# A change to a kernel

A Trainium2 kernel in raw Bass. Each change is traced through the code before it is run; then its result is given, and at the end why.

## The inputs

The reference program's inputs, by name, type and shape:

~~~text
x: float32 [64, 128, 128]
ctx_512: float32 [64, 120, 64]
L0_xattn_Wq: float32 [128, 128]
L0_xattn_Wkv: float32 [256, 64]
L0_xattn_Wo: float32 [128, 128]
L0_ffn_Wr: float32 [8, 128]
L0_ffn_br: float32 [8]
L0_ffn_W1: float32 [8, 512, 128]
L0_ffn_b1: float32 [8, 512]
L0_ffn_W2: float32 [8, 128, 512]
L0_ffn_b2: float32 [8, 128]
L1_xattn_ln1_g: float32 [128]
L1_xattn_ln1_b: float32 [128]
L1_xattn_ln2_g: float32 [128]
L1_xattn_ln2_b: float32 [128]
L1_xattn_a1_wq: float32 [16, 128, 32]
L1_xattn_a1_wk: float32 [16, 128, 32]
L1_xattn_a1_wv: float32 [16, 128, 32]
L1_xattn_a1_li1_w: float32 [512, 128]
L1_xattn_a1_li1_b: float32 [128]
L1_xattn_a1_lnx_g: float32 [128]
L1_xattn_a1_lnx_b: float32 [128]
L1_xattn_a1_lny_g: float32 [128]
L1_xattn_a1_lny_b: float32 [128]
L1_xattn_a1_ln3_g: float32 [128]
L1_xattn_a1_ln3_b: float32 [128]
L1_xattn_a1_li2_w: float32 [128, 512]
L1_xattn_a1_li2_b: float32 [512]
L1_xattn_a1_li3_w: float32 [512, 128]
L1_xattn_a1_li3_b: float32 [128]
L1_xattn_a2_wq: float32 [16, 128, 32]
L1_xattn_a2_wk: float32 [16, 64, 32]
L1_xattn_a2_wv: float32 [16, 64, 32]
L1_xattn_a2_li1_w: float32 [512, 128]
L1_xattn_a2_li1_b: float32 [128]
L1_xattn_a2_lnx_g: float32 [128]
L1_xattn_a2_lnx_b: float32 [128]
L1_xattn_a2_lny_g: float32 [64]
L1_xattn_a2_lny_b: float32 [64]
L1_xattn_a2_ln3_g: float32 [128]
L1_xattn_a2_ln3_b: float32 [128]
L1_xattn_a2_li2_w: float32 [128, 512]
L1_xattn_a2_li2_b: float32 [512]
L1_xattn_a2_li3_w: float32 [512, 128]
L1_xattn_a2_li3_b: float32 [128]
L1_ffn_router_w: float32 [128, 64]
L1_ffn_w1: float32 [64, 128, 128]
L1_ffn_w2: float32 [64, 64, 128]
~~~

## The kernel

This version passes the check below. Parts that the changes do not touch are left out, as marked.

~~~python
import concourse.bass as bass
from concourse import mybir
from contextlib import ExitStack
F32 = mybir.dt.float32
BF16 = mybir.dt.bfloat16
I32 = mybir.dt.int32
U32 = mybir.dt.uint32
ALU = mybir.AluOpType
ACT = mybir.ActivationFunctionType
AX = mybir.AxisListType
P = 128
TOK = 128
CTX = 120
LAT = 64
HEADS = 16
NG = 4
D0 = 8
# ... lines 18 to 23 stand in the diff
class Unit:
    def __init__(self, base, i, per, r):
        self.base, self.i, self.per, self.r = base, i, per, r
# ... lines 27 to 30 left out
def build_program(nc, t, out, NB=64):
# ... lines 32 to 45 left out
    with ctx:
        def sb(name, shape, dt=F32):
            return ctx.enter_context(nc.sbuf_tensor(name, shape, dt))
        def sem(name):
            return ctx.enter_context(nc.semaphore(name))
# ... lines 51 to 59 left out
        cst = sb("cst", [P, CST_WIDTH])
        cst_i = sb("cst_i", [P, CSTI_WIDTH], I32)
        ident = cst[:, 0:128]
        ones32 = cst[:, 128:160]
        iota64 = cst[:, 160:224]
        slot0 = cst[:, 224:232]
        kmask = cst[:, 232:236]
# ... lines 67 to 72 stand in the diff
        ltri = sb("ltri", [P, P], BF16)
        onesb = sb("onesb", [P, P], BF16)
        zeros = sb("zeros", [P, P])
        wqT0 = sb("wqT0", [P, P])
        wkvT0 = sb("wkvT0", [LAT, 2 * P])
        woT0 = sb("woT0", [P, P])
# ... lines 79 to 87 stand in the diff
        qT = sb("qT", [P, 2, 512])
        kT = sb("kT", [P, 512])
        kbd = sb("kbd", [P, NG, 512])
        vS = sb("vS", [P, 2, 512])
# ... lines 92 to 95 left out
        den = sb("den", [P, 2, HEADS])
        rd = sb("rd", [P, HEADS])
        rdx = sb("rdx", [P, 512])
        rS = sb("rS", [P, 512])
        oT = sb("oT", [P, 2, 512])
# ... lines 101 to 107 stand in the diff
        shared = sb("shared", [P, 1024])
        xxb = shared[:, 0:512].rearrange("p (u d) -> p u d", d=P)
# ... lines 110 to 117 left out
        z3T = sb("z3T", [P, P])
        xnS = sb("xnS", [P, 2, P])
        xnT = sb("xnT", [P, P])
# ... lines 121 to 161 left out
        etile, stile, btile = (rS[0:1, at:at + TILES0] for at in (0, P, 2 * P))
        etile_i = sb("etile_i", [1, TILES0], I32)
        base_i = sb("base_i", [1, TILES0], I32)
        kT2 = pTm
        pTb = kbd
# ... lines 167 to 173 stand in the diff
        cb = [vS[:, 0, :], vS[:, 1, :], oT[:, 0, :], oT[:, 1, :]]
        poS = pT[:, 0, :].rearrange("p (b d) -> p b d", d=P)
# ... lines 176 to 180 left out
        core = ctx.enter_context(nc.psum_tensor("core", [P, 4, 512], F32))
        bank = [core[:, i, :] for i in range(4)]
        bank += [ctx.enter_context(nc.psum_tensor(f"bank{i}", [P, 512], F32)) for i in range(4, 8)]
        sbank, tbank = bank[0:2], bank[2:4]
        obank, dbank = bank[4], bank[5]
        m0, m1 = bank[6], bank[7]
        s_const = sem("s_const")
        s_load0 = sem("s_load0")
        s_load = sem("s_load")
        s_x = [sem("s_x_first"), sem("s_x_rest")]
        s_ffnw = sem("s_ffnw")
        s_made = sem("s_made")
        s_init = sem("s_init")
        s_c0 = sem("s_c0")
        s_prep = sem("s_prep")
        s_prep_pe = sem("s_prep_pe")
        s_q, s_k, s_v = sem("s_q"), sem("s_k"), sem("s_v")
        s_kd = [sem(f"s_kd{g}") for g in range(NG)]
        s_s = sem("s_s")
        s_max = sem("s_max")
        s_exp = sem("s_exp")
# ... lines 202 to 206 left out
        s_r = sem("s_r")
        s_rs = sem("s_rs")
# ... lines 209 to 215 stand in the diff
        s_cvar, s_crstd = sem("s_cvar"), sem("s_crstd")
        s_z, s_c = sem("s_z"), sem("s_c")
        s_ht = sem("s_ht")
        s_zT = sem("s_zT")
        s_qps, s_kps, s_vps = sem("s_qps"), sem("s_kps"), sem("s_vps")
# ... lines 221 to 226 left out
        s_z3, s_z3t, s_z3T = sem("s_z3"), sem("s_z3t"), sem("s_z3T")
# ... lines 228 to 231 left out
        s_xn, s_xnt, s_xnT = sem("s_xn"), sem("s_xnt"), sem("s_xnT")
# ... lines 233 to 263 left out
        N_LOADS = 2 * 17
        FIRST = min(8, NB // 2)
        NINIT = -(-(SLOTS0 // P) // P) + 2
        class Work:
# ... lines 268 to 274 left out
            def n(self, each, k=0):
                return self.i * (self.per * each) + ((self.base + self.off) * each + k)
            def l(self, each, k=0):
                return self.i * (self.per * each) + (self.off * each + k)
            def b(self, each, k=0):
                return self.i * (2 * each) + (self.first * each + k)
            def gb(self, each, k=0):
                return self.i * (2 * each) + ((self.base + self.first) * each + k)
# ... lines 283 to 297 left out
        def pipeline_b(eng, half):
# ... lines 299 to 302 left out
            def fixed(p):
                def at(d):
                    q = p + d
                    if 2 <= q < 2 * NB - 2:
                        return seq(0, q + 2)
                    ends = {-2: (0, 0, 0), 0: (1, 1, 0), 2 * NB - 1: (2 * NB - 2, NB - 2, 1),
                            2 * NB + 1: (2 * NB - 1, NB - 1, 1)}
                    return Work(0, 4, *ends[q], NB) if q in ends else None
# ... lines 311 to 336 left out
        def _(sp):
            x_v = t["x"].rearrange("b s d -> s b d")
            c_v = t["ctx"].rearrange("b s d -> s b d")
            sp.dma_start(cst[:, :], t["cst"]).then_inc(s_const, 16)
# ... lines 341 to 351 left out
            def load_layer1():
                for a in range(2):
                    for n, dst in (("wq", wq), ("wk", wk), ("wv", wv), ("li1", li1), ("li2", li2),
                                   ("li3", li3), ("b2c", b2c)):
                        rows = LAT if (a == 1 and n in ("wk", "wv")) else P
                        sp.dma_start(dst[a][0:rows, :], t[f"{n}{a}"]).then_inc(s_load, 16)
                    for n, dst in (("li1b", li1b), ("li3b", li3b), ("g_ln", g_ln), ("b_ln", b_ln)):
                        sp.dma_start(dst[a][:, :], t[f"{n}{a}"].partition_broadcast(P)).then_inc(s_load, 16)
                    for k, n in enumerate(("lnxg", "lnxb", "lnyg", "lnyb", "ln3g", "ln3b")):
                        rows = LAT if (a == 1 and n.startswith("lny")) else P
                        sp.dma_start(cols[0:rows, a, k:k + 1], t[f"{n}{a}"]).then_inc(s_load, 16)
            def start_lists():
# ... lines 364 to 367 left out
                for at in range(0, rows, P):
                    n = min(P, rows - at)
                    sp.dma_start(list0_rows[at:at + n, :], padlist0[0:n, :]).then_inc(s_init, 16)
# ... lines 371 to 381 left out
            def store_xn(v, dst):
                sp.wait_ge(s_xn, v.gb(1, 1))
# ... lines 384 to 386 left out
            def spread_keys(h):
                w = 4 * h.T
                for g in range(NG):
                    if g == 0:
                        sp.wait_ge(s_k, h.n(1, 1))
# ... lines 392 to 397 left out
            def half_a(at):
# ... lines 399 to 402 left out
                if at(0):
                    sp.dma_start(c_rows[at(0).batch], zeros4).then_inc(s_c0, 16)
# ... lines 405 to 410 left out
            def tile_ids(i, k, more):
                at = sp.value_load(base_i[0:1, bass.ds(i * RING + k, 1)], min_val=0,
# ... lines 413 to 416 left out
                sp.dma_start(ids[:, k:k + 1], list0_d[bass.ds(at, P), :]).then_inc(s_ids[k], 16)
# ... lines 418 to 475 left out
        def _(pe):
            mm, tr = nc.tensor.matmul, nc.tensor.transpose
            def scores(u, g):
                s, T = u.slot, u.T
                if g == 0:
                    pe.wait_ge(s_q, u.n(1, 1))
# ... lines 482 to 507 left out
            def values(u, g):
                s, T = u.slot, u.T
                pe.wait_ge(s_pt[g % 2], u.n(2, g // 2 + 1))
                if g == 0:
                    pe.wait_ge(s_v, u.n(1, 1))
                    if positive(n := u.n(1, 0)):
                        pe.wait_ge(s_oT, n)
                if u.base == 0:
                    for j in range(4):
                        last = mm(obank[32 * j:32 * j + 32, 0:P],
                                  vS[0:T, s, (4 * g + j) * 32:(4 * g + j + 1) * 32],
                                  pT[0:T, g % 2, j * P:(j + 1) * P], start=(g == 0), stop=(g == 3))
                else:
                    w = pT
                    if u.a == 0:
                        w = pTm
                        pe.wait_ge(s_ptm, u.b(4, g + 1))
                    for c in range(4):
                        last = mm(obank[32 * c:32 * c + 32, g * P:(g + 1) * P],
                                  vS[0:T, s, (4 * c + g) * 32:(4 * c + g + 1) * 32],
                                  w[0:T, g % 2, c * P:(c + 1) * P], start=True, stop=True)
                last.then_inc(s_pv, 1)
# ... lines 530 to 537 left out
            def router_transpose(v, b):
                pe.wait_ge(s_xn, v.gb(1, 1))
                tr(b[:, 0:P], xnS[:, v.bs, :], ident).then_inc(s_xnt, 1)
            def router_logits(v, b, w, n):
                pe.wait_ge(s_xnT, v.gb(1, 1))
                mm(b[:, 0:n], xnT[:, :], w[:, :], start=True, stop=True).then_inc(s_lgps, 1)
            def router_counts(v, b, n):
                pe.wait_ge(s_mask, v.gb(1, 1))
# ... lines 546 to 551 left out
            def inputs_T(h):
                if h.base == 0:
                    pe.wait_ge(s_c, h.n(1, 1))
                elif h.a:
                    pe.wait_ge(s_c, h.gb(1, 1))
                pe.wait_ge(s_z, h.n(1, 1))
                last = tr(m0[:, 0:P], zS[:, :], ident)
                if h.base == 0 or h.a:
                    last = tr(m0[0:LAT, P:P + CTX], cS[:, :], ident[0:CTX, 0:CTX])
                last.then_inc(s_ht, 1)
            def half_a(at):
                u, t, t2, t3, h, h2 = at(0), at(-1), at(-2), at(-3), at(1), at(2)
# ... lines 564 to 566 left out
                if h:
                    pe.wait_ge(s_zT, h.n(1, 1))
# ... lines 569 to 589 left out
                if t:
                    pe.wait_ge(s_oT, t.n(1, 1))
                    if h:
                        pe.wait_ge(s_zT, h.n(1, 1))
# ... lines 594 to 597 left out
                if t3:
                    if h:
                        pe.wait_ge(s_v, h.n(1, 1))
# ... lines 601 to 606 left out
                if h2:
                    if t:
                        pe.wait_ge(s_nvar, t.n(1, 1))
                    inputs_T(h2)
                if u:
                    values(u, 2)
# ... lines 613 to 628 stand in the diff
                k, i = u.r % RING, u.i + u.r // RING
                pe.wait_ge(s_g[k], u.base * 2 + i * 16 + 16)
                if positive(n := u.count(1, -1)):
                    pe.wait_ge(s_gT, n)
                tr(bank[q][:, 0:P], xg[:, k, :], ident).then_inc(s_gt, 1)
# ... lines 634 to 668 left out
            def end0(last):
                u = Unit(0, last, RING, RING - 1)
                out0(u.shift(-1), 0, expert(pe, last, RING - 2))
                hidden_t0(u, 1)
# ... lines 673 to 679 stand in the diff
                              start=True, stop=True)
                last.then_inc(done, 1)
            def score_rows(u):
                s, T = u.slot, u.T
                pe.wait_ge(s_q, u.n(1, 1))
                pe.wait_ge(s_k, u.n(1, 1))
                if positive(n := u.l(2, 0)):
                    pe.wait_ge(s_pexp, n)
                for c in range(4):
                    for g in range(NG):
                        r = slice(32 * g, 32 * g + 32)
                        last = mm(core[:, g, c * T:(c + 1) * T], qT[r, s, c * P:(c + 1) * P],
                                  kT2[r, s, c * T:(c + 1) * T], start=True, stop=True)
                last.then_inc(s_score, 1)
            def denominators(t):
# ... lines 695 to 703 stand in the diff
                pe.wait_ge(s_v, t.n(1, 1))
                if t.a == 0:
                    pe.wait_ge(s_pmask, t.b(2, 2))
                for g in range(NG):
                    w = pTb[:, g, :] if t.a else pTmb[g // 2][:, g % 2, :]
                    for c in range(4):
                        last = mm(obank[32 * c:32 * c + 32, g * P:(g + 1) * P],
                                  vS[0:T, s, (4 * c + g) * 32:(4 * c + g + 1) * 32],
                                  w[0:T, c * P:(c + 1) * P], start=True, stop=True)
                last.then_inc(s_val, 1)
            def score_columns(u):
                s, T = u.slot, u.T
                pe.wait_ge(s_nmT, u.l(1, 1))
                for c in range(4):
                    for g in range(NG):
                        r = slice(32 * g, 32 * g + 32)
                        mm(core[0:T, g, c * P:(c + 1) * P], kT2[r, s, c * T:(c + 1) * T],
                           qT[r, s, c * P:(c + 1) * P], start=(c == 0), stop=False,
                           skip_group_check=True)
                    for g in range(NG):
                        r = slice(32 * g, 32 * g + 32)
                        last = mm(core[0:T, g, c * P:(c + 1) * P], pick[r, c, 0:T], nmT[r, :],
# ... lines 726 to 741 stand in the diff
                    pe.wait_ge(s_z3, t2.l(1, 1))
                    tr(m1[:, 0:P], z3[:, :], ident).then_inc(s_z3t, 1)
# ... lines 744 to 754 stand in the diff
                    last.then_inc(s_li3, 1)
                if h:
                    pe.wait_ge(s_zT, h.n(1, 1))
# ... lines 758 to 766 stand in the diff
                if h:
                    if t:
                        pe.wait_ge(s_oTb, t.l(1, 1))
                    project(h, obank, wq[h.a], zT[:, :], TOK, s_qps)
# ... lines 771 to 782 stand in the diff
                    last.then_inc(s_li1, 1)
                if h:
                    pe.wait_ge(s_k, h.n(1, 1))
                    mm(dbank[0:h.T, :], y[:, :], wv[h.a][0:h.rk, :], start=True, stop=True)\
                        .then_inc(s_vps, 1)
                if t:
                    pe.wait_ge(s_xo, t.l(1, 1))
                if t4 and t4.a:
                    router_logits(t4, m0, rw1, E1)
                    pe.wait_ge(s_lg, t4.gb(1, 1))
# ... lines 793 to 800 stand in the diff
                pe.wait_ge(s_h, u.count(1, 1))
                pe.wait_ge(s_hT, u.count(1, -1))
                pe.nop(nofuse=True)
                tr(bank[4 + q][:, 0:P], glu[:, q, :], ident).then_inc(s_htr, 1)
# ... lines 805 to 834 left out
            def step_c(i, k):
# ... lines 836 to 841 left out
                tr(bank[q][0:E1, 0:P], poS[:, k, 0:E1], ident).then_inc(s_pot, 1)
# ... lines 843 to 853 left out
        def _(act):
            af = nc.scalar.activation
# ... lines 856 to 870 left out
            def pt_even(u, g):
# ... lines 872 to 874 left out
                af(pT[0:u.T, 0, :], tbank[0][0:u.T, :], ACT.Copy).then_inc(s_pt[0], 1)
            def copy_spread(t, width):
# ... lines 877 to 879 left out
                af(rS[:, 0:width], dbank[:, 0:width], ACT.Copy).then_inc(s_rs, 1)
            def inputs_T(h):
                act.wait_ge(s_ht, h.n(1, 1))
                if h.base == 0 or h.a:
                    af(cT[:, :], m0[0:LAT, P:P + CTX], ACT.Copy)
                af(zT[:, :], m0[:, 0:P], ACT.Copy).then_inc(s_zT, 1)
            def copy_xnT(v, b):
                act.wait_ge(s_xnt, v.gb(1, 1))
                af(xnT[:, :], b[:, 0:P], ACT.Copy).then_inc(s_xnT, 1)
            act.wait_ge(s_x[0], 32)
            def half_a(at):
                u, t, t2, h, h2 = at(0), at(-1), at(-2), at(1), at(2)
# ... lines 892 to 896 left out
                if h2:
                    if positive(n := h2.n(1, 0)):
                        act.wait_ge(s_ht, n)
                    act.nop(nofuse=True)
                    af(cS[:, :], ctx_sb[:, h2.batch, :], ACT.Copy).then_inc(s_c, 1)
# ... lines 902 to 908 left out
                if h2:
                    inputs_T(h2)
            pipeline_a(act, half_a, before_loop=lambda: act.wait_ge(s_x[1], 32))
            def relu(u, q):
                act.wait_ge(s_htr, u.count(1, 1))
                if positive(n := u.count(1, -1)):
                    act.wait_ge(s_yps, n)
# ... lines 916 to 958 stand in the diff
                    af(e4[:, :], v8[:, 0:TOPK], ACT.Exp, bias=nv0[:, :]).then_inc(s_el, 1)
                if t2:
                    act.wait_ge(s_li2, t2.l(1, 1))
                    for c in range(4):
# ... lines 963 to 968 stand in the diff
                act.wait_ge(s_h, u.count(1, -1))
                af(silu[:, q, 0:I1], bank[2 + q][:, 0:I1], ACT.Silu).then_inc(s_sil, 1)
            def last_slot(u, k, q):
                act.wait_ge(s_y, u.count(1, 1))
                af(ylast[96:128, k, :], bank[6 + q][96:128, 0:P], ACT.Copy).then_inc(s_yl, 1)
# ... lines 974 to 985 left out
            def step_c(i, k):
# ... lines 987 to 990 left out
                af(poS[:, k, 0:E1], pover[:, bass.ds(i * RC + k, 1), :].rearrange("p o e -> p (o e)"),
                   ACT.Copy).then_inc(s_po, 1)
# ... lines 993 to 995 left out
                af(poT[0:E1, k, :], bank[k % 2][0:E1, 0:P], ACT.Copy).then_inc(s_poT, 1)
# ... lines 997 to 1002 left out
        def _(pool):
# ... lines 1004 to 1054 left out
                def after(last):
                    for k in range(RING - LAG, RING):
                        scatter(Unit(base, last, RING, k), k, dst, idx)
# ... lines 1058 to 1063 left out
            def mask_pair(u, k):
                pool.wait_ge(s_pexp, u.l(2, k + 1))
                pool.nop(nofuse=True)
                if k == 0 and positive(n := u.l(1, 0)):
                    pool.wait_ge(s_val, n)
# ... lines 1069 to 1073 left out
            def half_b(at):
                u, t, t2, t3, t6, h2 = at(0), at(-1), at(-2), at(-3), at(-6), at(2)
# ... lines 1076 to 1086 left out
                if h2:
# ... lines 1088 to 1093 left out
                    if h2.a:
                        pool.wait_ge(s_cvar, h2.b(1, 1))
                        pool.nop(nofuse=True)
                        rstd(st_c, CTX).then_inc(s_crstd, 1)
                if t3 and t3.a:
                    pool.wait_ge(s_nvar, t3.gb(1, 1))
                    pool.nop(nofuse=True)
                    rstd(st_n).then_inc(s_nrstd, 1)
                if h2:
                    pool.wait_ge(s_xvar, h2.l(1, 1))
# ... lines 1104 to 1111 stand in the diff
                        pool.nop(nofuse=True)
                    g_.tensor_tensor(xxb[:, h2.ring, :], xx[:, :], li1b[h2.a][:, :], ALU.add)\
                        .then_inc(s_xxb, 1)
                if t6 and t6.a:
                    pool.wait_ge(s_dest, t6.gb(1, 1))
                    pool.nop(nofuse=True)
# ... lines 1118 to 1137 left out
            def step_c(i, k):
# ... lines 1139 to 1144 left out
                g_.tensor_tensor(csum2[:, k % 2, 0:256], cb[k][:, 0:256], cb[k][:, 256:512],
                                 ALU.add).then_inc(s_cs, 1)
# ... lines 1147 to 1152 left out
        def _(dve):
            v_ = nc.vector
            def after():
                dve.drain()
            def copy(o, i):
                return v_.tensor_copy(o, i)
# ... lines 1159 to 1178 left out
            def pt_odd(u, g):
# ... lines 1180 to 1182 left out
                copy(pT[0:u.T, 1, :], tbank[1][0:u.T, :]).then_inc(s_pt[1], 1)
            def denominators(u):
                dve.wait_ge(s_exp, u.n(4, 4))
                v_.reciprocal(rd[:, :], den[:, u.slot, :])
                after()
                if positive(n := u.n(1, 0)):
                    dve.wait_ge(s_r, n)
                if u.base == 0:
                    last = copy(rdx[:, 0:P].rearrange("p (j g x) -> p j g x", j=4, x=D0),
                                rd[:, :].rearrange("p (g j) -> p j g", j=4).unsqueeze(3)
                                .to_broadcast([P, 4, 4, D0]))
                else:
                    last = copy(rdx[:, :].rearrange("p (h x) -> p h x", x=D1),
                                rd[:, :].unsqueeze(2).to_broadcast([P, HEADS, D1]))
                last.then_inc(s_rd, 1)
            def finish_core(u, width):
                dve.wait_ge(s_rs, u.n(1, 1))
                dve.wait_ge(s_pv, u.n(4, 4))
                v_.tensor_tensor(oT[:, u.slot, 0:width], obank[:, 0:width], rS[:, 0:width],
                                 ALU.mult).then_inc(s_oT, 1)
            def bcast(col, n):
                return col.unsqueeze(2).to_broadcast([P, 4, n])
# ... lines 1205 to 1211 left out
            copy(ltri[:, :], xx[:, :]).then_inc(s_made, 1)
# ... lines 1213 to 1218 left out
            def project_a(h):
                s = h.slot
                dve.wait_ge(s_qps, h.n(1, 1))
                copy(qT[:, s, 0:P], m1[:, 0:P]).then_inc(s_q, 1)
                if positive(n := h.n(16, 0)):
                    dve.wait_ge(s_kd[3], n)
                v_.tensor_tensor(kT[:, 0:4 * CTX].rearrange("p (j t) -> p j t", j=4),
                                 m1[:, P:P + CTX].unsqueeze(1).to_broadcast([P, 4, CTX]),
                                 bcast(kmask, CTX), ALU.mult).then_inc(s_k, 1)
# ... lines 1228 to 1233 left out
                last.then_inc(s_v, 1)
# ... lines 1235 to 1246 left out
            def dest_a(v):
# ... lines 1248 to 1262 left out
                copy(dest[:, s, 0:1], dest_f[:, 0:1]).then_inc(s_dest, 1)
            def half_a(at):
                u, t, t2, t3, h, h2 = at(0), at(-1), at(-2), at(-3), at(1), at(2)
# ... lines 1266 to 1272 left out
                if t2:
                    dve.wait_ge(s_nrstd, t2.n(1, 1))
                    if positive(n := t2.pair(16)):
                        dve.wait_ge(s_xnd[t2.bs], n)
                    normalise(xnS[:, t2.bs, :], xres[:, t2.batch, :], st_n).then_inc(s_xn, 1)
# ... lines 1278 to 1282 left out
                if h2:
                    dve.wait_ge(s_hrstd, h2.n(1, 1))
                    normalise(zS[:, :], xres[:, h2.batch, :], st_h).then_inc(s_z, 1)
# ... lines 1286 to 1297 left out
                if t2:
                    dve.wait_ge(s_lgps, t2.n(1, 1))
                    v_.tensor_tensor(lg[:, 0:E0], dbank[:, 0:E0], br0[:, :], ALU.add).then_inc(s_lg, 1)
# ... lines 1301 to 1313 left out
            v_.tensor_reduce(etile[:, :], mp, AX.X, ALU.add)
            v_.tensor_tensor(mp2, mp, nt_f[:, 0:7].unsqueeze(1).to_broadcast([1, TILES0, 7]), ALU.mult)
            after()
            v_.tensor_reduce(stile[:, :], mp2, AX.X, ALU.add)
            after()
            v_.tensor_tensor(btile[:, :], tilenum, stile[:, :], ALU.subtract)
            after()
            v_.tensor_scalar(stile[:, :], etile[:, :], float(NTOK), None, ALU.mult)
# ... lines 1322 to 1347 stand in the diff
                                      max_val=E0 - 1)
            def tokens_T(u, q):
# ... lines 1350 to 1352 left out
                copy(xgT[:, q, :], bank[q][:, 0:P]).then_inc(s_gT, 1)
# ... lines 1354 to 1381 left out
            def context_norm(h, step):
                if step == 0:
                    norm_stats(st_c, ctx_sb[:, h.batch, :], s_cvar, CTX)
                else:
                    dve.wait_ge(s_crstd, h.b(1, 1))
                    if positive(n := h.n(1, 0)):
                        dve.wait_ge(s_ht, n)
                    dve.nop(nofuse=True)
                    normalise(cS[:, :], ctx_sb[:, h.batch, :], st_c, CTX).then_inc(s_c, 1)
# ... lines 1391 to 1400 left out
            def second_norm(h):
                src = xp[:, h.bs, :] if h.a else xres[:, h.batch, :]
                dve.wait_ge(s_hrstd, h.n(1, 1))
                v_.scalar_tensor_tensor(tmp[:, :], src, st_h[:, 6:7], g_ln[h.a][:, :],
                                        ALU.subtract, ALU.mult)
# ... lines 1406 to 1408 left out
                v_.scalar_tensor_tensor(xx[:, :], tmp[:, :], st_h[:, 9:10], b_ln[h.a][:, :],
                                        ALU.mult, ALU.add)
                after()
# ... lines 1412 to 1425 stand in the diff
                v_.max(out=v8[:, :], in_=lg[:, :])
                after()
                v_.tensor_scalar(nv0[:, :], v8[:, 0:1], -1.0, None, ALU.mult).then_inc(s_v8, 1)
                v_.max_index(i8[:, :], v8[:, :], lg[:, :])
                after()
                copy(i8f[:, :], i8[:, 0:TOPK])
                after()
                v_.tensor_tensor(oh4[:, :, :], iota64.unsqueeze(1).to_broadcast([P, TOPK, E1]),
# ... lines 1434 to 1437 left out
                copy(mask_b[:, :], mask_f[:, :]).then_inc(s_mask, 1)
            def positions(v):
                dve.wait_ge(s_cum, v.gb(1, 1))
# ... lines 1441 to 1445 left out
                v_.scalar_tensor_tensor(over[:, :], pos[:, :], float(CAP), mask_f[:, :],
                                        ALU.is_ge, ALU.mult).then_inc(s_pos, 1)
            def destinations(v):
# ... lines 1449 to 1463 left out
                copy(dest[:, s, :], dest_f[:, :]).then_inc(s_dest, 1)
            def row_maxima(u):
                T = u.T
                dve.wait_ge(s_score, u.l(1, 1))
                v_.tensor_reduce(nm[:, :].rearrange("p (g k) -> p g k", g=NG)[:, :, 0:4],
                                 core[:, :, 0:4 * T].rearrange("p g (c t) -> p g c t", c=4),
                                 AX.X, ALU.max, negate=True).then_inc(s_nm, 1)
            def half_b(at):
                u, t, t2, t3, t4, t5, t6 = (at(0), at(-1), at(-2), at(-3), at(-4), at(-5), at(-6))
                h, h2 = at(1), at(2)
                if t2:
                    dve.wait_ge(s_3rstd, t2.l(1, 1))
                    normalise(z3[:, :], xo[:, :], st_3).then_inc(s_z3, 1)
# ... lines 1477 to 1483 stand in the diff
                if t3:
                    dve.wait_ge(s_ss, t3.l(1, 1))
                    dve.wait_ge(s_li3, t3.l(1, 1))
                    dst = xres[:, t3.batch, :] if t3.a else xp[:, t3.bs, :]
                    v_.tensor_tensor(dst, m1[:, 0:P], ss[:, :], ALU.add).then_inc(s_sum, 1)
# ... lines 1489 to 1505 left out
                if t:
# ... lines 1507 to 1509 left out
                        dve.wait_ge(s_ss, n)
                    v_.tensor_tensor(xo[:, :], m0[:, 0:P], xxb[:, t.ring, :], ALU.add)\
# ... lines 1512 to 1519 stand in the diff
                if t5 and t5.a:
                    positions(t5)
                if t3 and t3.a:
                    dve.wait_ge(s_nrstd, t3.gb(1, 1))
# ... lines 1524 to 1535 left out
            def gate(u, q):
                dve.wait_ge(s_sil, Unit(0, u.i, RING, u.r).count(1, 1))
                dve.wait_ge(s_htr, u.count(1, -1))
                v_.tensor_tensor(glu[:, q, q * I1:(q + 1) * I1], bank[2 + q][:, I1:2 * I1], silu[:, q, 0:I1],
                                 ALU.mult).then_inc(s_h, 1)
            def gate_T(u, q):
                dve.wait_ge(s_htr, u.count(1, 1))
                dve.wait_ge(s_yps, u.count(1, -1))
                copy(h0T[:, q, 0:P], bank[4 + q][:, 0:P]).then_inc(s_hT, 1)
            def result1(i, k, d):
# ... lines 1546 to 1550 left out
                v_.tensor_scalar(yS[:, k, :], bank[6 + k % 2][:, 0:P], wcol[:, k:k + 1], None,
                                 ALU.mult).then_inc(s_y, 1)
# ... lines 1553 to 1572 left out
            def step_c(i, k):
# ... lines 1574 to 1576 left out
                v_.tensor_tensor(acc[:, k, :],
                                 xres[:, bass.ds(i * RC + k, 1), :].rearrange("p o d -> p (o d)"),
                                 bank[2 + q][:, 0:P], ALU.add).then_inc(s_acc, 1)
                dve.wait_ge(s_cs, u.count(1, 1))
                v_.tensor_tensor(acc2[:, k, :], csum2[:, q, 0:P], csum2[:, q, P:2 * P], ALU.add)
# ... lines 1582 to 1584 left out
                v_.tensor_tensor(outS[:, k, :], acc[:, k, :], acc2[:, k, :], ALU.add)\
                    .then_inc(s_fin, 1)
            for k in range(RC):
                step_c(0, k)
# ... lines 1589 to 1595 stand in the diff
    c = np.zeros((P, CST_WIDTH), np.float32)
    p = np.arange(P)
# ... lines 1598 to 1601 left out
    c[:, 232:236] = (p[:, None] // D0) % 4 == np.arange(4)
    c[:, 236] = -0.5
# ... lines 1604 to 1609 stand in the diff
    for s in range(2):
        n[:, 256 + s] = p + TOK * s - 2 * TOK
        for k in range(TOPK):
            n[:, 258 + 4 * s + k] = k * ntok + p + TOK * s - 2 * TOK
# ... lines 1614 to 1663 left out
~~~

## The check

Each version is built for the chip and then run in the instruction-level simulator with its race detector on. The run must end, and the outputs must be finite and agree with the reference within bounds. A version can fail by a data race, a semaphore race, a deadlock, NaN or inf, wrong values, a read of memory that it has not written, or a refusal by the build. The simulator fills memory that was never written with NaN and refuses most reads of bytes that still belong to an earlier tile.

## Change 1, to the kernel above

~~~diff
--- before.py
+++ after.py
@@ -18,6 +18,7 @@
 D1 = 32
 E0, FF0 = 8, 512
 E1, TOPK, CAP, I1 = 64, 4, 128, 64
+SCALE = float(D1) ** -0.5
 EPS = 1e-5
 def positive(n):
     return not isinstance(n, int) or n > 0
@@ -67,6 +68,7 @@
         neghalf = cst[:, 236:237]
         tilenum = cst[0:1, 238:238 + TILES0]
         pick = cst[:, 318:830].rearrange("p (c t) -> p c t", c=4)
+        headcol = cst[:, 830:958].rearrange("p (g m) -> p g m", g=NG)
         padlist0 = cst_i[:, 0:128]
         padlist1 = cst_i[:, 128:256]
         tokid = cst_i[:, 256:258]
@@ -79,9 +81,9 @@
         wrT0 = sb("wrT0", [P, E0])
         br0 = sb("br0", [P, E0])
         rw1 = sb("rw1", [P, E1])
-        wq, wk, wv, li1, li2, li3, bv = ([sb(f"{n}{a}", [P, 512]) for a in (1, 2)]
-                                         for n in ("wq", "wk", "wv", "li1", "li2", "li3", "bv"))
-        bq, bk, b2c = ([sb(f"{n}{a}", [P, 4]) for a in (1, 2)] for n in ("bq", "bk", "b2c"))
+        wq, wk, wv, li1, li2, li3 = ([sb(f"{n}{a}", [P, 512]) for a in (1, 2)]
+                                     for n in ("wq", "wk", "wv", "li1", "li2", "li3"))
+        b2c = [sb(f"b2c{a}", [P, 4]) for a in (1, 2)]
         li1b, li3b, g_ln, b_ln = ([sb(f"{n}{a}", [P, P]) for a in (1, 2)]
                                   for n in ("li1b", "li3b", "g_ln", "b_ln"))
         cols = sb("cols", [P, 2, 6])
@@ -101,7 +103,10 @@
         zS = sb("zS", [P, P])
         zT = sb("zT", [P, P])
         cS = sb("cS", [CTX, LAT])
-        cT = sb("cT", [LAT, CTX])
+        yT = sb("yT", [P, P])
+        cT = yT[0:LAT, 0:CTX]
+        denS = sb("denS", [P, P])
+        denT = sb("denT", [P, P])
         yb = sb("yb", [P, 2, P])
         tmp = sb("tmp", [P, P])
         xx = sb("xx", [P, P])
@@ -167,7 +172,6 @@
         pTmb = (prob, pT)
         nm = padlist0.bitcast(F32)
         nmT = padlist1.bitcast(F32)
-        lnden = rdx
         list1 = kbd[:, 0, 0:2 * (E1 + 4)].rearrange("p (e c) -> p e c", c=2)
         list1_i = list1.bitcast(I32)
         y127 = kbd[0:E1, 1, 0:P]
@@ -209,7 +213,7 @@
         s_oT = sem("s_oT")
         s_score, s_nm, s_nmt, s_nmT = sem("s_score"), sem("s_nm"), sem("s_nmt"), sem("s_nmT")
         s_scoreT, s_pexp, s_pmask = sem("s_scoreT"), sem("s_pexp"), sem("s_pmask")
-        s_den, s_ln, s_rden = sem("s_den"), sem("s_ln"), sem("s_rden")
+        s_den, s_denS, s_rden = sem("s_den"), sem("s_denS"), sem("s_rden")
         s_val, s_oTb = sem("s_val"), sem("s_oTb")
         s_hvar, s_hrstd = sem("s_hvar"), sem("s_hrstd")
         s_xvar, s_xrstd = sem("s_xvar"), sem("s_xrstd")
@@ -613,16 +617,6 @@
                 if t3:
                     pe.wait_ge(s_cumr, t3.n(1, 1))
             pipeline_a(pe, half_a)
-            pe.wait_ge(s_load, 16 * N_LOADS)
-            for a in range(2):
-                rk = LAT if a else P
-                pe.wait_ge(s_prep, 3 * a + 1)
-                for c in range(4):
-                    w = slice(c * P, (c + 1) * P)
-                    mm(m0[:, c:c + 1], wq[a][:, w], cols[:, a, 1:2], start=True, stop=True)
-                    mm(m0[:, 4 + c:5 + c], wk[a][0:rk, w], cols[0:rk, a, 3:4], start=True, stop=True)
-                    mm(m0[:, 8 + c:9 + c], li2[a][:, w], cols[:, a, 5:6], start=True, stop=True)
-                mm(m1[:, :], tmp[0:rk, :], wv[a][0:rk, :], start=True, stop=True).then_inc(s_prep_pe, 1)
             pe.wait_ge(s_map, 1)
             pe.wait_ge(s_ffnw, 64)
             def tokens_in(u, q):
@@ -673,7 +667,7 @@
                 out0(u, 1, expert(pe, last, RING - 1))
             tokens_in(Unit(0, 0, RING, 0), 0)
             ring_rounds(pe, TILES0, tile0, end0)
-            pe.wait_ge(s_prep, 6)
+            pe.wait_ge(s_load, 16 * N_LOADS)
             def project(h, b, w, x, T, done):
                 for c in range(4):
                     last = mm(b[:, c * T:(c + 1) * T], w[:, c * P:(c + 1) * P], x,
@@ -695,9 +689,9 @@
                 pe.wait_ge(s_pexp, t.l(2, 2))
                 for g in range(NG):
                     for c in range(4):
-                        last = mm(dbank[32 * c:32 * c + 32, g * P:(g + 1) * P],
-                                  ones32[0:t.T, :], pTb[0:t.T, g, c * P:(c + 1) * P],
-                                  start=True, stop=True)
+                        last = mm(dbank[32 * c:32 * c + 32, 0:P],
+                                  headcol[0:t.T, g, :], pTb[0:t.T, g, c * P:(c + 1) * P],
+                                  start=(g == 0), stop=(g == 3))
                 last.then_inc(s_den, 1)
             def values_b(t):
                 s, T = t.slot, t.T
@@ -726,16 +720,9 @@
                                   start=False, stop=(c == 3), skip_group_check=True)
                 last.then_inc(s_scoreT, 1)
             def half_b(at):
-                u, t, t2, t3, t4, t5, h, h2 = (at(0), at(-1), at(-2), at(-3), at(-4), at(-5),
-                                               at(1), at(2))
-                y = cT if h and h.a else zT
+                u, t, t2, t3, t4, t5, h = (at(0), at(-1), at(-2), at(-3), at(-4), at(-5), at(1))
                 if u:
                     score_rows(u)
-                if t:
-                    if u:
-                        pe.wait_ge(s_v, u.n(1, 1))
-                    denominators(t)
-                    values_b(t)
                 if t3:
                     pe.wait_ge(s_gelu, t3.l(1, 1))
                 if t2:
@@ -744,11 +731,26 @@
                 if t4 and t4.a:
                     pe.wait_ge(s_xn, t4.gb(1, 1))
                     tr(m1[:, P:2 * P], xnS[:, t4.bs, :], ident).then_inc(s_xnt, 1)
-                if t2:
-                    pe.wait_ge(s_z3T, t2.l(1, 1))
-                if t4 and t4.a:
-                    pe.wait_ge(s_xnT, t4.gb(1, 1))
+                if h:
+                    if h.a:
+                        pe.wait_ge(s_c, h.gb(1, 1))
+                    pe.wait_ge(s_z, h.n(1, 1))
+                    last = tr(m0[:, 0:P], zS[:, :], ident)
+                    if h.a:
+                        last = tr(m0[0:LAT, P:P + CTX], cS[:, :], ident[0:CTX, 0:CTX])
+                    last.then_inc(s_ht, 1)
+                if t:
+                    if u:
+                        pe.wait_ge(s_v, u.n(1, 1))
+                    denominators(t)
+                    if u:
+                        pe.wait_ge(s_q, u.n(1, 1))
+                    values_b(t)
                 if t3:
+                    if t2:
+                        pe.wait_ge(s_z3T, t2.l(1, 1))
+                    if t4 and t4.a:
+                        pe.wait_ge(s_xnT, t4.gb(1, 1))
                     for c in range(4):
                         last = mm(m1[:, 0:P], hT[:, c * P:(c + 1) * P], li3[t3.a][:, c * P:(c + 1) * P],
                                   start=(c == 0), stop=(c == 3))
@@ -758,9 +760,10 @@
                 if u:
                     pe.wait_ge(s_nm, u.l(1, 1))
                     tr(m0[:, 0:P], nm[:, :], ident).then_inc(s_nmt, 1)
+                y = cT if h and h.a else yT
                 if h:
                     if t:
-                        pe.wait_ge(s_ln, t.l(1, 1))
+                        pe.wait_ge(s_denS, t.l(1, 1))
                     project(h, dbank, wk[h.a][0:h.rk, :], y[:, :], h.T, s_kps)
                 if u:
                     score_columns(u)
@@ -771,12 +774,15 @@
                 if t2:
                     if t3:
                         pe.wait_ge(s_sum, t3.l(1, 1))
+                    pe.wait_ge(s_z3T, t2.l(1, 1))
                     for c in range(4):
                         last = mm(m1[:, c * P:(c + 1) * P], li2[t2.a][:, c * P:(c + 1) * P],
                                   z3T[:, :], start=True, stop=True)
                     last.then_inc(s_li2, 1)
                 if t:
                     pe.wait_ge(s_oTb, t.l(1, 1))
+                    if u:
+                        pe.wait_ge(s_nmT, u.l(1, 1))
                     for g in range(4):
                         last = mm(m0[:, 0:P], oT[:, t.slot, g * P:(g + 1) * P],
                                   li1[t.a][:, g * P:(g + 1) * P], start=(g == 0), stop=(g == 3))
@@ -793,8 +799,6 @@
                 if t5 and t5.a:
                     router_counts(t5, m0, E1)
                     pe.wait_ge(s_cumr, t5.gb(1, 1))
-                if h2:
-                    inputs_T(h2)
             pipeline_b(pe, half_b)
             pe.wait_ge(s_w1, 32)
             def glu_t(u, q):
@@ -916,43 +920,48 @@
                 af(h0T[:, q, :], bank[4 + q][:, :], ACT.Relu).then_inc(s_hT, 1)
             ring_rounds(act, TILES0, lambda i, k, more: relu(Unit(0, i, RING, k), k % 2),
                         lambda last: None)
-            def keys(h):
-                act.wait_ge(s_kps, h.l(1, 1))
-                T = h.T
-                for c in range(4):
-                    last = af(kT2[:, h.slot, c * T:(c + 1) * T], dbank[:, c * T:(c + 1) * T],
-                              ACT.Identity, bias=bk[h.a][:, c:c + 1])
-                last.then_inc(s_k, 1)
+            def inputs_b(h):
+                act.wait_ge(s_ht, h.n(1, 1))
+                if positive(n := h.l(1, 0)):
+                    act.wait_ge(s_vps, n)
+                if h.a:
+                    af(cT[:, :], m0[0:LAT, P:P + CTX], ACT.Identity,
+                       bias=cols[0:LAT, 1, 3:4], scale=cols[0:LAT, 1, 2:3])
+                else:
+                    af(yT[:, :], m0[:, 0:P], ACT.Identity, bias=cols[:, 0, 3:4], scale=cols[:, 0, 2:3])
+                af(zT[:, :], m0[:, 0:P], ACT.Identity, bias=cols[:, h.a, 1:2], scale=cols[:, h.a, 0:1])\
+                    .then_inc(s_zT, 1)
             def half_b(at):
                 u, t, t2, t4, t5, h = at(0), at(-1), at(-2), at(-4), at(-5), at(1)
+                if t2:
+                    act.wait_ge(s_z3t, t2.l(1, 1))
+                    if t4 and t4.a:
+                        act.wait_ge(s_xnt, t4.gb(1, 1))
+                    af(z3T[:, :], m1[:, 0:P], ACT.Identity, bias=cols[:, t2.a, 5:6], scale=cols[:, t2.a, 4:5])\
+                        .then_inc(s_z3T, 1)
+                if t4 and t4.a:
+                    act.wait_ge(s_xnt, t4.gb(1, 1))
+                    af(xnT[:, :], m1[:, P:2 * P], ACT.Copy).then_inc(s_xnT, 1)
                 if h:
-                    inputs_T(h)
+                    inputs_b(h)
                 if t:
                     act.wait_ge(s_den, t.l(1, 1))
-                    af(lnden[:, :], dbank[:, :], ACT.Ln).then_inc(s_ln, 1)
-                    act.wait_ge(s_ln, t.l(1, 1))
                     if positive(n := t.l(1, 0)):
-                        act.wait_ge(s_oTb, n)
-                    af(rS[:, :], lnden[:, :], ACT.Exp, scale=-1.0).then_inc(s_rden, 1)
-                if t4 and t4.a:
-                    act.wait_ge(s_xnt, t4.gb(1, 1))
-                if t2:
-                    act.wait_ge(s_z3t, t2.l(1, 1))
-                    af(z3T[:, :], m1[:, 0:P], ACT.Copy).then_inc(s_z3T, 1)
-                if t4 and t4.a:
-                    af(xnT[:, :], m1[:, P:2 * P], ACT.Copy).then_inc(s_xnT, 1)
+                        act.wait_ge(s_rden, n)
+                    af(denS[:, :], dbank[:, 0:P], ACT.Copy).then_inc(s_denS, 1)
                 if u:
                     act.wait_ge(s_nmt, u.l(1, 1))
                     af(nmT[:, :], m0[:, 0:P], ACT.Copy).then_inc(s_nmT, 1)
                 if h:
-                    keys(h)
+                    act.wait_ge(s_kps, h.l(1, 1))
+                    af(kT2[:, h.slot, 0:4 * h.T], dbank[:, 0:4 * h.T], ACT.Copy).then_inc(s_k, 1)
                 if u:
                     act.wait_ge(s_scoreT, u.l(1, 1))
                     if positive(n := u.l(1, 0)):
                         act.wait_ge(s_val, n)
                     for k in range(2):
-                        af(pTb[0:u.T, 2 * k:2 * k + 2, :], core[0:u.T, 2 * k:2 * k + 2, :], ACT.Exp)\
-                            .then_inc(s_pexp, 1)
+                        af(pTb[0:u.T, 2 * k:2 * k + 2, :], core[0:u.T, 2 * k:2 * k + 2, :], ACT.Exp,
+                           scale=SCALE).then_inc(s_pexp, 1)
                 if t5 and t5.a:
                     act.wait_ge(s_v8, t5.b(1, 1))
                     af(expl[:, :], lg[:, :], ACT.Exp, bias=nv0[:, :], accum_out=esum[:, :])
@@ -963,6 +972,11 @@
                         last = af(hT[:, c * P:(c + 1) * P], m1[:, c * P:(c + 1) * P], ACT.Gelu,
                                   bias=b2c[t2.a][:, c:c + 1])
                     last.then_inc(s_gelu, 1)
+                if h:
+                    act.wait_ge(s_vps, h.l(1, 1))
+                    if positive(n := h.l(1, -1)):
+                        act.wait_ge(s_val, n)
+                    af(vS[0:h.T, h.slot, :], dbank[0:h.T, :], ACT.Copy).then_inc(s_v, 1)
             pipeline_b(act, half_b)
             def silu_part(u, q):
                 act.wait_ge(s_hps, u.count(1, 1))
@@ -1104,8 +1118,9 @@
                     pool.nop(nofuse=True)
                     rstd(st_x)
                     pool.drain()
-                    pool.wait_ge(s_ht, h2.n(1, 0))
-                    pool.nop(nofuse=True)
+                    if positive(n := h2.n(1, 0)):
+                        pool.wait_ge(s_ht, n)
+                        pool.nop(nofuse=True)
                     normalise(zS[:, :], xx[:, :], st_x).then_inc(s_z, 1)
                     if positive(n := h2.l(1, -3)):
                         pool.wait_ge(s_xo, n)
@@ -1322,26 +1337,11 @@
             after()
             v_.scalar_tensor_tensor(base_i[:, :], btile[:, :], float(P), stile[:, :], ALU.mult, ALU.add)
             copy(etile_i[:, :], etile[:, :]).then_inc(s_map, 1)
-            SCALE = float(D1) ** -0.5
             dve.wait_ge(s_init, 16 * NINIT)
             v_.memset(nm[:, :], 0.0)
             dve.wait_ge(s_load, 16 * N_LOADS)
             for a in range(2):
-                rk = LAT if a else P
-                if a:
-                    after()
-                copy(tmp[0:rk, :], cols[0:rk, a, 3:4].to_broadcast([rk, P])).then_inc(s_prep, 1)
-                dve.wait_ge(s_prep_pe, a + 1)
-                v_.tensor_scalar(bq[a][:, :], m0[:, 0:4], SCALE, None, ALU.mult)
-                copy(bk[a][:, :], m0[:, 4:8])
-                v_.tensor_tensor(b2c[a][:, :], m0[:, 8:12], b2c[a][:, :], ALU.add)
-                copy(bv[a][:, :], m1[:, :]).then_inc(s_prep, 1)
-                v_.tensor_scalar(wq[a][:, :], wq[a][:, :], cols[:, a, 0:1], SCALE, ALU.mult, ALU.mult)
-                v_.tensor_scalar(wk[a][0:rk, :], wk[a][0:rk, :], cols[0:rk, a, 2:3], None, ALU.mult)
-                v_.tensor_scalar(wv[a][0:rk, :], wv[a][0:rk, :], cols[0:rk, a, 2:3], None, ALU.mult)
                 v_.tensor_tensor(li3b[a][:, :], li3b[a][:, :], li1b[a][:, :], ALU.subtract)
-                v_.tensor_scalar(li2[a][:, :], li2[a][:, :], cols[:, a, 4:5], None, ALU.mult)\
-                    .then_inc(s_prep, 1)
             dve.wait_ge(s_ffnw, 64)
             def expert(i, k):
                 return dve.value_load(etile_i[0:1, bass.ds(i * RING + k, 1)], min_val=0,
@@ -1412,14 +1412,16 @@
                 norm_stats(st_x, xx[:, :], s_xvar)
             def queries(h):
                 dve.wait_ge(s_qps, h.n(1, 1))
-                v_.tensor_tensor(qT[:, h.slot, :].rearrange("p (c t) -> p c t", c=4),
-                                 obank[:, :].rearrange("p (c t) -> p c t", c=4),
-                                 bcast(bq[h.a][:, :], TOK), ALU.add).then_inc(s_q, 1)
-            def values(h):
-                T = h.T
-                dve.wait_ge(s_vps, h.l(1, 1))
-                v_.tensor_tensor(vS[0:T, h.slot, :], dbank[0:T, :], bv[h.a][0:T, :], ALU.add)\
-                    .then_inc(s_v, 1)
+                copy(qT[:, h.slot, :], obank[:, :]).then_inc(s_q, 1)
+            def reciprocals(t):
+                dve.wait_ge(s_denS, t.l(1, 1))
+                v_.transpose(out=denT[:, :], in_=denS[:, :])
+                after()
+                v_.reciprocal(rd[:, :].rearrange("p (g b) -> p b g", g=NG),
+                              denT[:, :].rearrange("p (b m) -> p b m", b=4)[:, :, 0:NG])
+                after()
+                v_.transpose(out=rS[:, :].rearrange("p (h x) -> p h x", x=D1),
+                             in_=rd[:, :].unsqueeze(2).to_broadcast([P, HEADS, D1])).then_inc(s_rden, 1)
             def choose(v):
                 dve.wait_ge(s_lg, v.gb(1, 1))
                 dve.nop(nofuse=True)
@@ -1477,7 +1479,8 @@
                 if u:
                     row_maxima(u)
                 if t:
-                    dve.wait_ge(s_rden, t.l(1, 1))
+                    reciprocals(t)
+                    after()
                     dve.wait_ge(s_val, t.l(1, 1))
                     v_.tensor_tensor(oT[:, t.slot, :], obank[:, :], rS[:, :], ALU.mult)\
                         .then_inc(s_oTb, 1)
@@ -1512,8 +1515,6 @@
                         .then_inc(s_xo, 1)
                     after()
                     norm_stats(st_3, xo[:, :], s_3var)
-                if h:
-                    values(h)
                 if t4 and t4.a:
                     dve.wait_ge(s_lgps, t4.gb(1, 1))
                     copy(lg[:, :], m0[:, 0:E1]).then_inc(s_lg, 1)
@@ -1589,7 +1590,7 @@
             with dve.Fori(1, NB // RC) as i:
                 for k in range(RC):
                     step_c(i, k)
-CST_WIDTH = 238 + 80 + 512
+CST_WIDTH = 238 + 80 + 512 + 128
 CSTI_WIDTH = 256 + 2 + 8
 def constants(np, NB):
     ntok = NB * TOK
@@ -1604,6 +1605,8 @@
     c[:, 238:318] = np.arange(80)
     for k in range(4):
         c[p % 32 == k, 318 + 128 * k:318 + 128 * k + 128] = 1.0
+    for g in range(4):
+        c[:, 830 + 32 * g + g] = 1.0
     n = np.zeros((P, CSTI_WIDTH), np.int32)
     n[:, 0:128] = ntok + np.arange(P)
     n[:, 128:256:2] = (TOPK * ntok + p)[:, None]
~~~

### Trace

1. The hunks, in order.
- Constants: `SCALE` becomes a module constant; `headcol` = `cst[:, 830:958]`.
- `bv`, `bq`, `bk` go; `b2c` stays.
- `cT` becomes a view of the new `yT`; `denS` and `denT` are added; `lnden` goes; `s_ln` becomes `s_denS`.
- PE: the bias block (`s_prep`, `s_prep_pe`) goes; the wait becomes `s_load`. `denominators` writes `dbank[:, 0:P]`. `half_b` moves the transposes of `zS`/`cS` from `h2` to `h`, moves the waits on `s_z3T`/`s_xnT`, and adds waits on `s_q`, `s_denS`, `s_nmT`, `s_z3T`.
- ACT: `inputs_b` applies the norm affine; `denS`, `kT2` and `vS` copies; `SCALE` in the Exp; `z3T`/`xnT` move to the front.
- Pool: the `s_ht` wait is guarded by `positive`.
- DVE: weight folding goes; `queries` is a copy; `reciprocals` is added; `values` goes.
- Host: `CST_WIDTH` grows by 128 and `headcol` is filled.

2. Algebra. Formerly `wq`, `wk`, `wv` and `li2` were scaled by columns of `cols`, and biases came from matmuls with columns 1, 3, 5. Now `zT` gets scale column 0 and bias column 1, `yT`/`cT` columns 2 and 3, `z3T` columns 4 and 5. This is the same product. `SCALE` moves to `ACT.Exp, scale=SCALE`, applied after the negated maximum is added in PSUM, so the exponent is SCALE*(s - max). No wrong value arises here.

3. Denominators. `headcol[:, g, m]` is 1 only at m = g, from `c[:, 830 + 32 * g + g] = 1.0`; the last index is 830+99 = 929, below 958. Row 32c+g of `dbank` thus holds the sum for (c, g), and other rows get zero. Each c has its own quadrant and its own start at g == 0, so no group clears another's bits. Block transposition gives `denT[32c+i, 32b+m]` for token 32b+i. `reciprocal` reads m = 0..3 only, so the zeros are never inverted. The second transpose sends `rd[32c+i, 4g+b]` to `rS[32c+x, 128g+32b+i]`, matching `obank`. Does a stale `denS` arise? ACT waits `s_rden` at t.l(1, 0), which follows the reading transpose. The layout holds. VectorE transposes in 32x32 blocks, as used here; whether the builder takes the broadcast 3-D input is not visible.

4. Space: `bv` frees 4096 bytes and `bq`/`bk` 64; additions are 512 for `cst`, 1024 for `denS`/`denT`, and 32 for `yT` over `cT`. Net shrink.

5. Schedule of part b. `fixed` gives units at q = 2..2NB-3, plus q = -2, 0, 2NB-1, 2NB+1. With NB = 64 these are -2, 0, 2..125, 127, 129; q = -1, 1, 126, 128 are None. The ends 127 and 129 have a = 1. Guards on a neighbour must therefore be tested at the gaps.

6. `dbank` at p = 2: u = 2, h = 3, t (q = 1) is None, so the `s_v` wait for u inside `if t` is skipped. Can `project(h, dbank, ...)` overwrite V of u while ACT still copies it? PE first runs `pe.wait_ge(s_zT, h.n(1, 1))`. ACT increments that in `inputs_b(h)`, issued after the `vS` copy of the preceding trip, and the Trainium skill's ScalarE queue is strict FIFO. Closed. With t present, `s_v` for u precedes `denominators`, and `s_denS` precedes the K projection.

7. `vS` reuse: ACT waits `s_val` at h.l(1, -1), so values of the unit two back, the same slot, are done. `yT`/`zT` reuse: `inputs_b` waits `s_vps` at h.l(1, 0); that matmul follows the Q and K projections on PE. Closed. `cols` is first read by ACT after `s_ht`, which PE raises after `s_load`.

8. `m0`: the transposes of h follow last trip's `s_xo`, `s_lg` and `s_cumr` waits. The `nm` transpose follows `s_zT`. `li1` into `m0` now waits `s_nmT`. Closed. `obank`: `values_b(t)` waits `s_q` of u, and Q of h waits `s_oTb`. Closed.

9. Progress: Pool's `zS` for h2 waits on `s_ht` of the previous unit, raised by PE mid-trip after `s_z` for h from an earlier trip. No cycle shows in the printed lines; the middle of Pool's `half_b` is left out.

10. `m1`, steady trip (p = 61): PE transposes `z3` into `m1[:, 0:P]` and, when t4.a, `xnS` into `m1[:, P:2 * P]`. ACT waits `s_xnt`, writes `z3T` (increments `s_z3T`), then copies `xnT` from `m1[:, P:2 * P]` (increments `s_xnT`). PE waits both, but those waits now stand inside `if t3:`. With t3 present they precede `li3` and `li2`. Fine.

11. Is t4.a with t2 present and t3 None possible? At p = 129: t4 = 125 (odd, taken as a = 1), t3 = 126 None, t2 = 127, u = 129. The moved waits are skipped. But `score_columns(u)` waits `s_nmT` of u, and ACT issues that copy after `xnT`. Closed by ACT's order.

12. At p = 131: t4 = 127 with a = 1 from `ends`; t3 = 128 None; t2 = 129; t = 130, u = 131, h = 132 all None. PE runs:
- `tr(m1[:, 0:P], z3[:, :], ident).then_inc(s_z3t, 1)`
- `tr(m1[:, P:2 * P], xnS[:, t4.bs, :], ident).then_inc(s_xnt, 1)`
- `if h`, `if t`, `if t3`, `if u` are all skipped
- `if t2:` skips `s_sum`, then `pe.wait_ge(s_z3T, t2.l(1, 1))`
- `li2` into `m1[:, c * P:(c + 1) * P]`, c = 0..3.
ACT runs the `z3T` copy with `.then_inc(s_z3T, 1)`, and only then `af(xnT[:, :], m1[:, P:2 * P], ACT.Copy)`.

13. Does anything hold the `li2` matmuls until the `xnT` copy has read? The only wait met is `s_z3T`, raised before that copy. `s_xnT` is waited later, in `router_logits(t4, ...)`, after `li2`. PE's lines between are all printed, so no hidden wait remains. The c = 1 matmul writes exactly columns P..2P that ACT reads, and the c = 0 matmul touches the same bank. The Trainium skill's PSUM page makes a TensorE write beside a ScalarE read in one bank and quadrant a collision, not an arbitration. The removed code waited `s_xnT` under `if t4 and t4.a:` independently of t3.

14. Does the trip exist? `half_b` reaches t6, and the last unit q = 129 must pass through t2, which is p = 131. So it runs on every schedule, with nothing ordering the two accesses.

15. Weighing: the unordered write/read of bank `m1` at the penultimate unit's router transpose is certain in program order. Next comes the less certain chance that the builder rejects the broadcast transpose. No value or deadlock fault was found. The forecast is a data race on `m1` between PE's `li2` and ACT's `xnT` copy.

Verdict before the run: it fails with a data race (chance of passing: 6 in 100).

### Result

The version failed with a data race.

~~~text
PsumBankConflict: PSUM bank conflict (core 0): PE WRITE(bank7) and the earlier Activation READ(bank7) both use PSUM bank 7, partitions 0-31, and nothing orders them: the earlier instruction is Activation instruction #3391 and engine PE is only synchronized with Activation instructions through #3390.
Prior Instruction I-9186 : ACT Activation wait:S[s_xnt]>=127 out=[dt.float32@xnT_set:[[128, 128], [1, 128]]] in=[dt.float32@bank7_set+128:[[512, 128], [1, 128]], 0, 1, 0] func=ActivationFunctionType.Copy  update:S[s_xnT]++1
Current Instruction I-7247 :  PE Matmult wait:S[s_z3T]>=128 out=[dt.float32@bank7_set:[[512, 128], [1, 128]]] in=[dt.float32@z3T_set:[[128, 128], [1, 128]], dt.float32@li22_set:[[512, 128], [1, 128]]] start_tensor_calc=True stop_tensor_calc=True tile_size=(128, 128) tile_position=(0, 0) 
~~~

## Trying a fix

Steps 12 and 13 found this fault. Bank7 is `m1`: Activation #3391 is the `xnT` copy with `s_xnt>=127` (t4 at q = 127), while PE's `li2` matmul waits only `s_z3T>=128` (t2 at q = 129), reached through #3390. A repair must take the `s_xnT` wait out of `if t3:`, so that it holds whenever t4.a does.

~~~diff
--- before.py
+++ after.py
@@ -747,9 +747,9 @@
                         pe.wait_ge(s_q, u.n(1, 1))
                     values_b(t)
+                if t4 and t4.a:
+                    pe.wait_ge(s_xnT, t4.gb(1, 1))
                 if t3:
                     if t2:
                         pe.wait_ge(s_z3T, t2.l(1, 1))
-                    if t4 and t4.a:
-                        pe.wait_ge(s_xnT, t4.gb(1, 1))
                     for c in range(4):
                         last = mm(m1[:, 0:P], hT[:, c * P:(c + 1) * P], li3[t3.a][:, c * P:(c + 1) * P],
~~~

PE now waits for the `xnT` copy before any later write to `m1`, also at p = 131. The copy needs only `s_xnt` and `s_z3t`, both raised by PE earlier in the same trip, so no cycle arises, and no count or allocation changes. In trips with t3 present the same waits are met before `li3`. The remaining risk is a fault hidden behind this one, in the last trips, the final expert phase or the output values. Chance of passing: 85 in 100.

The patched version passed the check.

The run confirms that the order the patch restores is enough in the build and the simulator; the patched version was not run on a chip. It cures the fault and takes back nothing of the change but the guard over this wait. It also adds a direct wait at p = 129: if t4.a holds there as step 11 takes it, PE now waits `s_xnT` before the `nm` transpose rather than reaching that order through `s_nmT`. Taking the wait out of `if t3:` is not the only repair, as the "must" before the run suggests: a second wait on `s_xnT`, under `if t4 and t4.a:` directly before the `li2` matmuls, would order the same two accesses.

## Why change 1 failed

The rule comes from the message and the Trainium skill's PSUM page: two engines in one bank and quadrant collide, even in disjoint columns, as the reported c = 0 matmul and the `xnT` copy are. By that page, if the two accesses overlap in time on trn2, the run ends with status 1004 and the colliding read mostly returns wrong data (not run here). The first kernel kept its wait under its own `if t4 and t4.a:`.

The trace in hindsight. The trace found the real cause. Steps 12 and 13 decided it, and the message bears them out. Step 9 rested on left-out parts of Pool's `half_b`, and step 11 took q = 125 as a = 1, since `seq` is not printed. Step 14 inferred the drain trip; the message's counts confirm it. Step 3's doubt about the broadcast transpose is settled for the build and simulator: the failing version got past the build, and the patched version keeps `reciprocals` and passed.

To carry over. When a wait is moved under another pipeline stage's guard, walk the fill and drain trips where stages are missing, and check that another engine's later write to the same PSUM bank and quadrant is still ordered after the last read, by a wait that the writing engine meets at or before that write, on a semaphore raised by that read or by a later compute instruction or drain of the reading engine, or by a chain of such waits.
